# A change to a kernel

A Trainium2 kernel in raw Bass. Each change is traced through the code before it is run; then its result is given, and at the end why.

## The inputs

From the reference program:

~~~python
kernel_name = 'mk_gnn_ffn_d1_gnn_r8_b69f6c'
~~~

The reference program's inputs, by name, type and shape:

~~~text
x: float32 [6250, 256]
src: int32 [106250]
dst: int32 [106250]
edge_attr3_1x1: float32 [106250, 1, 1]
L0_gnn_W: float32 [256, 256]
L0_gnn_w_att_src: float32 [1, 4, 64]
L0_gnn_w_att_dst: float32 [1, 4, 64]
L0_ffn_Wr: float32 [256, 8]
L0_ffn_br: float32 [8]
L0_ffn_W1: float32 [8, 256, 256]
L0_ffn_b1: float32 [8, 256]
L0_ffn_g1: float32 [8, 256]
L0_ffn_be1: float32 [8, 256]
L0_ffn_m1: float32 [8, 256]
L0_ffn_v1: float32 [8, 256]
L0_ffn_W2: float32 [8, 256, 256]
L0_ffn_b2: float32 [8, 256]
L0_ffn_g2: float32 [8, 256]
L0_ffn_be2: float32 [8, 256]
L0_ffn_m2: float32 [8, 256]
L0_ffn_v2: float32 [8, 256]
L0_ffn_Wo: float32 [8, 256, 256]
L0_ffn_bo: float32 [8, 256]
~~~

## The kernel

This version passes the check below. Parts that the changes do not touch are left out, as marked.

~~~python
from contextlib import ExitStack
import concourse.bass as bass
from concourse import mybir
ALU = mybir.AluOpType
ACT = mybir.ActivationFunctionType
AX = mybir.AxisListType
F32 = mybir.dt.float32
I32 = mybir.dt.int32
U32 = mybir.dt.uint32
F32R = mybir.dt.float32r
BF16 = mybir.dt.bfloat16
P = 128
NT = 125
D = 256
KC = D // P
H = 4
DH = D // H
ROW = D + H
ROWX = ROW + H
TE = 18
WIN = P * TE
TH = TE * H
EX = 8
SLOPE = 0.2
LN_EPS = 1e-5
BN_EPS = 1e-3
BIG = 1e37
TINY = 1e-30
RING = 2
LOW_AT = 12
NORMS = 4
SLOTS = 4
WINS = 4
FROM = 7
BEHIND = ((2, 1, 1, 0), (1, 1, 1, 0), (1, 1, 2, 0), (3, 1, 2, 1), (1, 1, 2, 1), (1, 1, 2, 1), (1, 1, 2, 1), (1, 1, 1, 0))
SEG = 2 * H
ROWS_CUT = ((0, 112), (112, NT))
TS = TE + 1
CHUNKS = 4
TC = TE // 2
PARTS = 3
X_GROUPS = (0, 1, 2, 4, 6, 9, 12, 15, 18, 21, 25)
X_AFTER = {0: 5, 3: 6, 6: 7, 9: 8, 12: 9}
FT = 3
class Pair:
    def __init__(self, n):
        self.n, self.half, self.par = n, n // 2, n % 2
        self.win = n % WINS
    def begins(self, d):
        return self.n < d
    def within(self, count):
        return self.n < count
    def tile(self, u):
        return self.n * 2 + u
    def slot(self, u):
        return self.tile(u) % SLOTS
    def __add__(self, d):
        return Pair(self.n + d)
def over_pairs(lo, hi, body):
    for n in range(lo, hi):
        body(Pair(n))
def over_stages(pairs, first, body):
    first(Pair(0))
    for n in range(-1, pairs):
        body(*(Pair(n + d) if 0 <= n + d < pairs else None for d in range(3)))
class Plan:
    def __init__(self, sums, place=1, bounds=3, new=1, rows=3, onehots=None, residuals=None, products=None, passes=(), low=(), turn=7):
        self.sums, self.place, self.bounds, self.new, self.rows, self.onehots = sums, place, bounds, new, rows, onehots
        self.residuals, self.passes, self.low, self.turn = residuals, passes, low, turn
        self.products = products or {s - 1: chunks for s, chunks in sums.items()}
    def begins(self, s):
        return [(k, tiles) for k, (r, tiles) in enumerate(self.passes) if r == s]
    def ends(self, s):
        return self.begins(s - 1)
    def weighs(self, s):
        if not self.ends(s) or self.begins(s):
            return []
        return (self.ends(s - 1) if self.begins(s - 1) else []) + self.ends(s)
ALL = tuple(range(CHUNKS))
FOUR = {3: (0,), 4: (1,), 5: (2,), 6: (3,)}
NEXT = {4: (0,), 5: (1,), 7: (2, 3)}
SPLIT = {1: (0,), 2: (1,), 4: (2,), 5: (3,)}
NONE = Plan({}, onehots={}, residuals={})
STEADY = Plan(FOUR, new=2, onehots=NEXT, residuals={6: (0, 1)}, passes=((0, (0, 1)),), low=ALL)
PLANS = {0: Plan({2: (0,), 3: (1,), 6: (2,), 7: (3,)}, place=2, new=6, rows=6, onehots={3: (0, 1), 8: (2, 3)},
# ... lines 86 to 94 left out
def plan_of(g):
    return PLANS.get(g.n, STEADY) if g is not None else NONE
def lows(g, c):
    return sum(len(plan_of(Pair(n)).low) for n in range(g.n)) + sum(k < c for k in plan_of(g).low)
def last_low(g, c):
    for order in reversed(range(g.n * CHUNKS + c)):
        if order % CHUNKS in plan_of(Pair(order // CHUNKS)).low:
            return order + 1
    return None
def found(g, k):
    return sum(len(plan_of(Pair(n)).passes) for n in range(g.n)) + k + 1
def before(f, s, steps):
    return (f, s - steps) if s >= steps else (f + -1, s - steps + EX)
class Chain:
    def __init__(self, eng, sem):
        self.eng, self.sem, self.base, self.count = eng, sem, 0, 0
    def start(self, base):
        self.base, self.count = base, 0
    def did(self, ins):
        ins.then_inc(self.sem, 1)
        self.count += 1
    def settle(self, alone=None):
        self.eng.wait_ge(self.sem, self.base + self.count)
        if alone is not None:
            self.eng.sem_inc(alone, 1)
def gnn_ffn_kernel(nc, x, src, dst, dist, W, att_src, att_dst, Wr, br, W1, b1, g1, be1, m1, v1, W2, b2, g2, be2,
                   m2, v2, Wo, bo, out):
    N = x.shape[0]
    E = src.shape[0]
    TILES = N // NT
    NP = TILES // 2
    EB = E // NT
    assert NP * 2 * NT == N and EB * NT == E and TILES + 1 <= P and NP >= 4
    EPAD = (-(E + WIN)) % P
    PADDED = E + WIN + EPAD
    with ExitStack() as ctx:
        def sb(name, shape, dt=F32):
            return ctx.enter_context(nc.sbuf_tensor(name, shape, dt))
        def bank(name):
            return ctx.enter_context(nc.psum_tensor(name, [P, 512], F32))
        def sem(name):
            return ctx.enter_context(nc.semaphore(name))
        table = nc.dram_tensor("table", [N, ROW], F32, kind="Internal").ap()
        src_pad = nc.dram_tensor("src_pad", [PADDED], I32, kind="Internal").ap()
        dst_pad = nc.dram_tensor("dst_pad", [PADDED + P], I32, kind="Internal").ap()
        dist_pad = nc.dram_tensor("dist_pad", [PADDED], F32, kind="Internal").ap()
        dst_low = nc.dram_tensor("dst_low", [PADDED], BF16, kind="Internal").ap()
# ... lines 142 to 156 left out
        pad_low = sb("pad_low", [P, TE], BF16)
        w1 = sb("w1", [P, EX * KC, D])
        w2 = sb("w2", [P, EX * KC, D])
        wo = sb("wo", [P, EX * KC, D])
        wr = sb("wr", [P, KC, EX])
        br_all = sb("br_all", [P, EX])
# ... lines 163 to 176 left out
        dist_win = sb("dist_win", [P, WINS, 2, TE])
        x_res = sb("x_res", [P, RING, 2, D])
        bounds = sb("bounds", [P, 2, 2, H])
        logit = sb("logit", [P, 2, SEG, TS])
        esrc, peak = logit[:, 0, :, :], logit[:, 1, :, :]
        prefix, suffix = sb("prefix", [P, SEG, TS]), sb("suffix", [P, SEG, TS])
        reset = sb("reset", [P, SEG * TS + 1])
        bound_row = sb("bound_row", [SEG, 2, P])
        row_reset, row_new = sb("row_reset", [SEG, 2 * P]), sb("row_new", [SEG, P - 1])
        row_max = sb("row_max", [SEG, 2 * P])
        ed = sb("ed", [P, SEG, TE])
        z = sb("z", [P, 2, SEG * TE])
        lz = z[:, 0, :].rearrange("p (s t) -> p s t", s=SEG)
        rden = sb("rden", [P, 2, H])
        stats = sb("stats", [P, 2, 6])
        mv = sb("mv", [P, 2, 2])
        std = sb("std", [P, 2])
        rstd = sb("rstd", [P, 2])
        t_mv = sb("t_mv", [P, NORMS, 2, 2])
        t_root = sb("t_root", [P, NORMS, 2])
        xn = sb("xn", [P, 2, D])
        x1 = sb("x1", [P, RING, 2, D])
        xT = sb("xT", [P, RING, KC, 2, NT])
        logit_r = sb("logit_r", [P, 2, EX])
        rsub = sb("rsub", [P, 2, EX])
        rexp = sb("rexp", [P, 2, EX])
        rmax = sb("rmax", [P, 2])
        rsum = sb("rsum", [P, 2])
        rinv = sb("rinv", [P, 2])
        gate = sb("gate", [P, RING, 2, EX])
        gate_t = sb("gate_t", [4 * EX, 2, NT], F32R)
        gate_parts = sb("gate_parts", [P, 2, 4, EX], F32R)
        h1 = sb("h1", [P, 2, KC, 2, NT])
        h2 = sb("h2", [P, 2, KC, 2, NT])
        bankA, bankB, bankC = bank("bankA"), bank("bankB"), bank("bankC")
        wgt = bankC[:, 512 - 2 * TH:512].rearrange("p (t h) -> p t h", h=H)
        rel = bankC[:, 256:256 + RING * 2 * TE].rearrange("p (r u t) -> p r u t", r=RING, u=2)
        bankE = [bank("bankE0"), bank("bankE1")]
        bankH1, bankH2, bankY = bank("bankH1"), bank("bankH2"), bank("bankY")
        attn_in, small_in, pads_src = sem("attn_in"), sem("small_in"), sem("pads_src")
        weights_in = sem("weights_in")
        consts = sem("consts")
        dve_step = sem("dve_step")
        fills = sem("fills")
        wx_ready, bn_turned, bn_sum, bn_root, bn_ready = (
            sem("wx_ready"), sem("bn_turned"), sem("bn_sum"), sem("bn_root"), sem("bn_ready"))
        t_x = [sem(f"t_x{i}") for i in range(len(X_GROUPS) - 1)]
        t_var, t_std, t_norm, t_turned, t_xT, t_ft, t_rows = (
            sem("t_var"), sem("t_std"), sem("t_norm"), sem("t_turned"), sem("t_xT"), sem("t_ft"), sem("t_rows"))
        t_kept = sem("t_kept")
        t_stored = [sem(f"t_stored{i}") for i in range(FT)]
        p_all, p_in, p_first, p_coarse, p_block, p_fetched, p_row, p_flag, p_ready = (
            sem("p_all"), sem("p_in"), sem("p_first"), sem("p_coarse"), sem("p_block"), sem("p_fetched"), sem("p_row"),
            sem("p_flag"), sem("p_ready"))
        setup_done = sem("setup_done")
        passed = sem("passed")
        win_in = [sem(f"win_in{i}") for i in range(WINS)]
        x_in = [sem("x_in0"), sem("x_in1")]
        dst_low_in = [sem("dst_low_in0"), sem("dst_low_in1")]
        win_first, low_first = sem("win_first"), sem("low_first")
        low_ready, low_stored = sem("low_ready"), sem("low_stored")
        rows_in = [sem(f"rows_in{i}") for i in range(SLOTS)]
        rel_ready = sem("rel_ready")
        bounds_turned, bounds_kept = sem("bounds_turned"), sem("bounds_kept")
        runs_ready, runs_turned, carry_ready, carry_back = (
            sem("runs_ready"), sem("runs_turned"), sem("carry_ready"), sem("carry_back"))
        onehot_ready, onehotT_ready, edge_done, ed_ready, parts_ready = (
            sem("onehot_ready"), sem("onehotT_ready"), sem("edge_done"), sem("ed_ready"), sem("parts_ready"))
        logit_ready, ex_ready, msg_ready, hi_ready, lo_ready, agg_done = (
            sem("logit_ready"), sem("ex_ready"), sem("msg_ready"), sem("hi_ready"), sem("lo_ready"), sem("agg_done"))
        var_ready, std_ready, xn_ready, xT_done, xT_ready = (
            sem("var_ready"), sem("std_ready"), sem("xn_ready"), sem("xT_done"), sem("xT_ready"))
        route_done, rsub_ready, rexp_ready, gate_ready, gateT_done, gateT_kept = (
            sem("route_done"), sem("rsub_ready"), sem("rexp_ready"), sem("gate_ready"), sem("gateT_done"),
            sem("gateT_kept"))
        bo_ready = sem("bo_ready")
        bias_done, bias_added = sem("bias_done"), sem("bias_added")
        h1_done, h1_kept, h2_done, h2_kept, y_done, y_added = (
            sem("h1_done"), sem("h1_kept"), sem("h2_done"), sem("h2_kept"), sem("y_done"), sem("y_added"))
        out_stored = [sem("out_stored0"), sem("out_stored1")]
        table2 = nc.dram_tensor("table2", [N, ROW], F32, kind="Internal").ap()
        CH = -(-E // P)
# ... lines 259 to 282 left out
        MAX_STEPS, SUM_STEPS, TILE_STEPS = 3, 5, 5
        def general(eng, path):
            eng.wait_ge(p_ready, 1)
            flag = eng.value_load(plan_i[0:1, P:P + 1], min_val=0, max_val=2 * P)
            with eng.If(flag > 0):
                path()
# ... lines 289 to 295 left out
        XALL = SLOTS * TE * ROW - (NP - 2) * 2 * D
        x_all = setup[:, XALL:SLOTS * TE * ROW]
        taken = 0
        def area(size):
            nonlocal taken
            taken += size
            assert taken <= XALL
            return setup[:, taken - size:taken]
# ... lines 304 to 316 left out
        J = TILES + 1
# ... lines 318 to 325 left out
        PER_WIN = 16 * 6
        PER_ROWS = 16 * TE
        def load_x(eng, k):
            lo, hi = X_GROUPS[k:k + 2]
            for p0, p1 in ROWS_CUT:
                if hi <= 2:
                    target = x_first[p0:p1, lo, :, :]
                else:
                    target = x_all[p0:p1, (lo - 2) * 2 * D:(hi - 2) * 2 * D].rearrange("p (k d) -> p k d", d=D)
                eng.dma_start(target, x.rearrange("(k p) d -> p k d", p=NT)[p0:p1, lo * 2:hi * 2, :]).then_inc(t_x[k], 16)
        def load_window(eng, g):
            for u in range(2):
                first = eng.value_load(plan_i[0:1, bass.ds(g.tile(u), 1)], min_val=0, max_val=E)
                for buf, dram, off in ((src_win, src_pad.bitcast(U32), 0), (dst_win, dst_pad, 1), (dist_win, dist_pad, 0)):
                    eng.dma_start(buf[:, g.win, u, :], dram[bass.ds(first + off, WIN)].rearrange("(p t) -> p t", t=TE)
                                  ).then_inc(win_first if g.begins(1) else win_in[g.win], 16)
        def window_here(eng, g):
            if g.begins(1):
                eng.wait_ge(win_first, PER_WIN)
            else:
                eng.wait_ge(win_in[g.win], (g.n // WINS + (g.win > 0)) * PER_WIN)
        def load_low(eng, a, u):
            first = eng.value_load(plan_i[0:1, bass.ds(a.tile(u), 1)], min_val=0, max_val=E)
            eng.dma_start(onehot_t[:, u, :], dst_low[bass.ds(first, WIN)].rearrange("(a t) -> a t", a=1).broadcast_to([P, WIN])
                          ).then_inc(low_first if a.begins(1) else dst_low_in[u], 16)
        @block.sync
        def _(sp):
            for k in range(4):
                load_x(sp, k)
            for p0, p1 in ROWS_CUT:
                sp.dma_start(dst_all[p0:p1, :], dst.rearrange("(a b) -> a b", a=NT)[p0:p1, :]).then_inc(p_all, 16)
            load_x(sp, 4)
            def store_rows(g):
                sp.wait_ge(t_kept, g.n * 2 + 2)
                for p0, p1 in ROWS_CUT:
                    sp.dma_start(table_pairs[g.n, p0:p1], ft_rows[p0:p1, g.n % FT, :, :]).then_inc(t_stored[g.n % FT], 16)
                if g.n in X_AFTER:
                    load_x(sp, X_AFTER[g.n])
            over_pairs(0, LOW_AT, store_rows)
            sp.wait_ge(low_ready, 1)
            for p0, p1 in ROWS_CUT:
                sp.dma_start(dst_low[0:E].rearrange("(a b) -> a b", a=NT)[p0:p1, :], dst_bf[p0:p1, :]).then_inc(low_stored, 16)
            sp.dma_start(dst_low[E:E + WIN].rearrange("(a b) -> a b", a=P), pad_low[:, :]).then_inc(low_stored, 16)
            over_pairs(LOW_AT, NP, store_rows)
            def load_weights():
                for buf, dram in ((w1, W1), (w2, W2), (wo, Wo)):
                    for q in range(4):
                        sp.dma_start(buf[:, q * 4:q * 4 + 4, :], dram.rearrange("e (c k) n -> k (e c) n", k=P)[:, q * 4:q * 4 + 4, :]
                                     ).then_inc(weights_in, 16)
            def all_stored(eng):
                for r in range(FT):
                    eng.wait_ge(t_stored[r], 32 * len(range(r, NP, FT)))
            def path():
                all_stored(sp)
                sp.wait_ge(low_stored, 48)
                sp.nop().then_inc(table_ready, 1)
                sp.sem_inc(res_free, 1)
                with sp.Fori(0, TILES) as j:
                    sp.wait_ge(res_ready, j + 1)
                    sp.dma_start(table2[bass.ds(j * NT, NT), :], gp_res[0:NT, :]).then_inc(res_stored, 16)
                    sp.wait_ge(res_stored, j * 16 + 16)
                    sp.sem_inc(res_free, 1)
                sp.wait_ge(sum_free, TILES * CH + 1)
                sp.dma_start(table.rearrange("(a b) c -> a (b c)", a=NT), table2.rearrange("(a b) c -> a (b c)", a=NT)).then_inc(gp_tables, 16)
                sp.dma_start(src_pad[0:N].rearrange("(p j) -> p j", p=NT), ids_i[0:NT, :]).then_inc(gp_tables, 16)
                sp.dma_start(dst_pad[1:1 + N].rearrange("(p j) -> p j", p=NT), ids_i[0:NT, :]).then_inc(gp_tables, 16)
                sp.dma_start(dst_pad[1 + N:1 + N + WIN].rearrange("(a b) -> a b", a=P), neg_fill[:, 0:TE]).then_inc(gp_tables, 16)
                sp.dma_start(dist_pad[0:N].rearrange("(p j) -> p j", p=NT), ones[0:NT, 0:TILES]).then_inc(gp_tables, 16)
                sp.dma_start(dst_low[0:N].rearrange("(p j) -> p j", p=NT), ids_low[0:NT, :]).then_inc(gp_tables, 16)
                sp.dma_start(dst_low[N:N + WIN].rearrange("(a b) -> a b", a=P), pad_low[:, :]).then_inc(gp_tables, 16)
                sp.wait_ge(gp_tables, 16 * 7)
                sp.wait_ge(gp_plan, 1)
                sp.nop().then_inc(setup_done, 1)
            general(sp, path)
            def load_res(g):
                sp.dma_start(x_res[0:NT, g.par, :, :], x_pairs[g.n]).then_inc(x_in[g.par], 16)
            def load_dst_low(a, u):
                sp.wait_ge(edge_done, a.tile(u) - 1)
                load_low(sp, a, u)
            def store(f):
                sp.wait_ge(y_added, f.n * EX + EX)
                sp.dma_start(out_pairs[f.n], x1[0:NT, f.par, :, :]).then_inc(out_stored[f.par], 16)
            for n in range(1, WINS):
                load_window(sp, Pair(n))
            load_res(Pair(0))
            load_res(Pair(1))
            def first(a):
                load_dst_low(a + 1, 0)
                load_dst_low(a + 1, 1)
                load_weights()
            def body(f, g, a):
                if f is not None and not f.begins(1):
                    store(f + -1)
                if g is not None and (g + WINS).within(NP):
                    sp.wait_ge(msg_ready, g.n * CHUNKS + (3 if len(plan_of(g).passes) > 1 else 1))
                    load_window(sp, g + WINS)
                if a is not None and (a + 1).within(NP):
                    load_dst_low(a + 1, 0)
                if g is not None and (g + 2).within(NP):
                    sp.wait_ge(xn_ready, g.n * 2 + 2)
                    load_res(g + 2)
                if a is not None and (a + 1).within(NP):
                    load_dst_low(a + 1, 1)
            over_stages(NP, first, body)
# ... lines 430 to 433 left out
        def _(pool):
# ... lines 435 to 506 left out
            def released(events):
                return [(sem, count) if r == 0 else None for sem, count, rows in events for r in range(rows)]
            def stage(f, behind):
                done = (f + 1) * CHUNKS
                for step, rows in enumerate(behind):
                    done += len(plan_of(Pair(f + 1)).sums.get(step, ()))
                    for sem, count, r in zip((h1_done, h2_done, y_done, agg_done),
                                             (f * EX + step + 1, f * EX + step, f * EX + step - 1, done), rows):
                        if r:
                            yield sem, count, r
            DENSE = 11
            full = ((2, 1, 1, 0), (1, 2, 1, 0), (1, 2, 1, 0), (3, 1, 2, 1), (1, 1, 2, 1), (1, 1, 2, 1), (1, 1, 2, 1), (1, 2, 1, 0))
            early = [None] * (TE + 5) + released((
                (runs_turned, 1, 2), (carry_back, 1, 5), (msg_ready, 1, 1), (agg_done, 1, 2), (agg_done, 2, 6),
                (runs_turned, 2, 2), (carry_back, 2, 5), (msg_ready, 3, 1), (agg_done, 3, 2), (agg_done, 4, 3), (xT_done, 1, 2),
                *stage(0, ((2, 0, 0, 0), (2, 2, 0, 0), (2, 1, 2, 0), (3, 1, 2, 1), (1, 1, 2, 1), (2, 1, 2, 0), (1, 1, 4, 1), (2, 1, 2, 0))),
                *stage(1, ((2, 1, 1, 0), (1, 2, 1, 0), (1, 2, 1, 0), (3, 1, 2, 1), (1, 1, 2, 1), (1, 1, 3, 2), (1, 1, 2, 1), (1, 2, 1, 0))),
                *(event for f in range(2, DENSE - 3) for event in stage(f, full)), *stage(DENSE - 3, full[:FROM])))
            assert len(early) >= DENSE * 2 * TE
            def pace(g, row):
                if g.n < DENSE:
                    event = early[g.n * 2 * TE + row]
                    if event is not None:
                        pool.wait_ge(*event)
                    return
                f, step, kind, r = Pair(g.n - 3), FROM, 0, row
                while r >= BEHIND[step % EX][kind]:
                    r -= BEHIND[step % EX][kind]
                    step, kind = (step, kind + 1) if kind < 3 else (step + 1, 0)
                f, step = f + step // EX, step % EX
                if r:
# ... lines 538 to 543 left out
                elif kind == 2:
                    pool.wait_ge(y_done, at - 1)
                else:
                    pool.wait_ge(agg_done, (f.n + 1) * CHUNKS + step - 2)
            def gather(g):
# ... lines 549 to 563 left out
        def _(pe):
            pe.wait_ge(consts, 10)
            t_bank = (bankE, [bankB, bankY])
            def turn_x(g):
                pe.wait_ge(t_norm, g.n * 2 + 2)
                if not g.begins(1):
                    pe.wait_ge(t_xT, g.n)
                for u in range(2):
                    for c in range(KC):
                        mm = pe.transpose(bankA[:, (u * KC + c) * NT:(u * KC + c + 1) * NT],
                                          xnt[0:NT, g.par, u, c * P:(c + 1) * P], ident[0:NT, 0:NT])
                mm.then_inc(t_turned, 1)
            def project(g):
                pe.wait_ge(t_xT, g.n + 1)
                if not g.begins(2):
                    pe.wait_ge(t_rows, (g.n - 1) * 2)
                for u in range(2):
                    for c in range(KC):
                        mm = pe.matmul(t_bank[g.par][u][0:NT, 0:ROWX], xT[:, g.par, c, u, :], wx[:, c, :],
                                       start=(c == 0), stop=(c == KC - 1))
                    mm.then_inc(t_ft, 1)
# ... lines 585 to 605 left out
            def turn_bounds(f, a):
                pe.wait_ge(rel_ready, a.n + 1)
                if f is not None:
                    pe.wait_ge(gateT_kept, f.n + 1)
                for k in range(2):
                    mm = pe.transpose((bankH1 if a.begins(1) else bankA)[0:SEG, k * P:(k + 1) * P], bounds[:, k, :, :].rearrange("p u h -> p (u h)"), ident[:, :])
                mm.then_inc(bounds_turned, 1)
            def turn_runs(a, k):
                pe.wait_ge(runs_ready, found(a, k))
                pe.transpose(bankC[0:SEG, 0:P], prefix[:, :, TE - 1], ident[:, :])
                pe.transpose(bankC[0:SEG, P:2 * P], suffix[:, :, 0], ident[:, :]).then_inc(runs_turned, 1)
            def turn_carry(a, k):
                pe.wait_ge(carry_ready, found(a, k))
                for way in range(2):
                    mm = pe.transpose(bankC[:, way * SEG:(way + 1) * SEG], row_max[:, way * P:(way + 1) * P], ident[0:SEG, 0:SEG])
                mm.then_inc(carry_back, 1)
            def to_edges(a):
                if a.begins(1):
                    pe.wait_ge(parts_ready, 1)
                else:
                    pe.wait_ge(ed_ready, a.n)
                for u in range(2):
                    pe.wait_ge(onehotT_ready, a.tile(u) + 1)
                    for t in range(TE):
                        mm = pe.matmul(bankB[:, 0:PARTS * SEG * TE].rearrange("p (k s t) -> p k s t", k=PARTS, t=TE)[:, :, u * H:(u + 1) * H, t],
                                       onehot_t[0:NT, u, t:WIN:TE], edst_parts[0:NT, :, a.tile(u) * H:(a.tile(u) + 1) * H],
# ... lines 632 to 653 left out
            def stay_busy(g, times):
                if g.begins(1):
                    for _ in range(times):
                        pe.matmul(bankY[0:NT, 0:NT], ident[0:NT, 0:NT], iota[0:NT, :], start=True, stop=True)
            def turn_x1(g):
                pe.wait_ge(xn_ready, g.n * 2 + 2)
                if (g + 1).within(NP):
                    pe.wait_ge(bounds_kept, g.n + 2)
                for u in range(2):
                    for c in range(KC):
                        mm = pe.transpose(bankA[:, (c * 2 + u) * NT:(c * 2 + u + 1) * NT],
                                          xn[0:NT, u, c * P:(c + 1) * P], ident[0:NT, 0:NT])
                mm.then_inc(xT_done, 1)
                stay_busy(g, 4)
            def route(g):
                pe.wait_ge(xT_ready, g.n + 1)
                for u in range(2):
                    for c in range(KC):
                        mm = pe.matmul(bankA[0:NT, u * EX:(u + 1) * EX], xT[:, g.par, c, u, :], wr[:, c, :],
                                       start=(c == 0), stop=(c == KC - 1))
                mm.then_inc(route_done, 1)
            def turn_gate(f):
                pe.wait_ge(gate_ready, f.n + 1)
                for u in range(2):
                    mm = pe.transpose(bankA[0:4 * EX, 256 + u * NT:256 + (u + 1) * NT],
                                      gate_parts[0:NT, u, :, :].rearrange("n k e -> n (k e)").bitcast(F32), ident[0:NT, 0:NT])
                mm.then_inc(gateT_done, 1)
            def out_bias(f):
                pe.wait_ge(gateT_kept, f.n + 1)
                if f.begins(1):
                    pe.wait_ge(bo_ready, 1)
                for u in range(2):
                    mm = pe.matmul(bankE[u][0:NT, 0:D], gate_t[:, u, :], bo_rows[:, :], start=True, stop=True)
                mm.then_inc(bias_done, 1)
            def layer(weights, e, operand, target, between):
                for hc in range(KC):
                    for c in range(KC):
                        mm = pe.matmul(target[:, hc * 2 * NT:(hc + 1) * 2 * NT],
                                       weights[:, e * KC + c, hc * P:(hc + 1) * P], operand(c),
                                       start=(c == 0), stop=(c == KC - 1))
                        if hc * KC + c < KC * KC - 1:
                            between()
                return mm
            def layer1(f, e, between):
                if e or not f.begins(1):
                    pe.wait_ge(h1_kept, f.n * EX + e)
                if e == 0:
                    pe.wait_ge(xT_ready, f.n + 1)
                    if f.begins(1):
                        pe.wait_ge(weights_in, 16 * 12)
                layer(w1, e, lambda c: xT[:, f.par, c, :, :].rearrange("p u n -> p (u n)"), bankH1, between).then_inc(h1_done, 1)
            def layer2(f, e, between):
                pe.wait_ge(h1_kept, f.n * EX + e + 1)
                if e or not f.begins(1):
                    pe.wait_ge(h2_kept, f.n * EX + e)
                layer(w2, e, lambda c: h1[:, e % 2, c, :, :].rearrange("p u n -> p (u n)"), bankH2, between).then_inc(h2_done, 1)
            def layer3(f, e, between):
                pe.wait_ge(h2_kept, f.n * EX + e + 1)
                if e or not f.begins(1):
                    pe.wait_ge(y_added, f.n * EX + e)
                for u in range(2):
                    for c in range(KC):
                        mm = pe.matmul(bankY[0:NT, u * D:(u + 1) * D], h2[:, e % 2, c, u, :], wo[:, e * KC + c, :],
                                       start=(c == 0), stop=(c == KC - 1))
                        if u * KC + c < 2 * KC - 1:
                            between()
                mm.then_inc(y_done, 1)
            def nothing():
                pass
            def first(a):
                turn_bounds(None, a)
                for pair in (a, a + 1):
                    for _ in to_edges(pair):
                        pass
            def body(f, g, a):
                small = to_edges(a) if f is not None and a is not None else iter(())
                plan = plan_of(g)
                for s in range(EX + 1):
                    run = f is not None and s < EX
                    if run:
                        layer1(f, s, nothing)
                        if s == 0:
                            route(f)
                        if s == 2:
                            out_bias(f)
                    for k, tiles in plan.ends(s):
                        turn_carry(g, k)
                        stay_busy(g, 12)
                    if a is not None and s == plan.bounds:
                        turn_bounds(f, a)
                        for _ in small:
                            pass
                    if run and (s >= 1 or not f.begins(1)):
                        layer2(*before(f, s, 1), nothing)
                    if run and s == 1:
                        turn_gate(f)
                    if g is not None and s == plan.turn:
                        turn_x1(g)
                    if run and (s >= 2 or not f.begins(1)):
                        layer3(*before(f, s, 2), nothing)
                    if g is not None:
                        for c in plan.sums.get(s, ()):
                            aggregate(g, c)
                            if c % 2:
                                stay_busy(g, 8 if c < 2 else 14)
                    for k, tiles in plan.begins(s):
                        turn_runs(g, k)
# ... lines 761 to 782 left out
        def _(act):
# ... lines 784 to 788 left out
            def root(g):
                act.wait_ge(t_var, g.n + 1)
                act.activation(t_root[0:NT, g.n % NORMS, :], t_mv[0:NT, g.n % NORMS, :, 1], ACT.Sqrt, bias=eps_ln[0:NT, :]).then_inc(t_std, 1)
            def keep_xT(g):
                act.wait_ge(t_turned, g.n + 1)
                if not g.begins(2):
                    act.wait_ge(t_ft, g.n * 2 - 2)
                act.activation(xT[:, g.par, :, :, :].rearrange("p c u n -> p u c n"),
                               bankA[:, 0:2 * KC * NT].rearrange("p (u c n) -> p u c n", u=2, c=KC),
                               ACT.Copy).then_inc(t_xT, 1)
            def keep_rows(g):
                act.wait_ge(t_ft, g.n * 2 + 2)
                if not g.begins(FT):
                    act.wait_ge(t_stored[g.n % FT], g.n // FT * 32)
                for u in range(2):
                    act.activation(ft_rows[0:NT, g.n % FT, u, :], t_bank[g.par][u][0:NT, 0:ROW], ACT.Copy).then_inc(t_kept, 1)
                    act.activation(edst[0:NT, bass.ds(g.n * 2 + u, 1), :].rearrange("p a h -> p (a h)"),
                                   t_bank[g.par][u][0:NT, ROW:ROWX], ACT.Copy).then_inc(t_rows, 1)
# ... lines 807 to 809 left out
            def turn(g):
                root(g)
                if not g.begins(3):
                    keep_xT(g + -2)
                if not g.begins(3):
                    keep_rows(g + -3)
                if g.n == 16:
                    act.wait_ge(bn_sum, 1)
                    act.activation(bn_cols[:, :, 4, :], bn_cols[:, :, 4, :], ACT.Sqrt).then_inc(bn_root, 1)
# ... lines 819 to 823 left out
            def keep_bounds(a):
                act.wait_ge(bounds_turned, a.n + 1)
                act.activation(bound_row[:].rearrange("r k e -> r (k e)"), (bankH1 if a.begins(1) else bankA)[0:SEG, 0:2 * P], ACT.Copy).then_inc(bounds_kept, 1)
            def keep_high(g, c):
                act.wait_ge(msg_ready, g.n * CHUNKS + c + 1)
                if last_low(g, c) is not None:
                    act.wait_ge(agg_done, last_low(g, c))
                cols = (c % 2) * TC
                act.activation(msg_hi[:], gath[:, g.slot(c // 2), cols:cols + TC, :], ACT.Copy).then_inc(hi_ready, 1)
            def exp_logits(g, k, tiles):
                act.wait_ge(logit_ready, found(g, k))
                for u in tiles:
                    ins = act.activation(gath[:, g.slot(u), :, D:ROW], lz[:, u * H:(u + 1) * H, :].rearrange("p h t -> p t h"), ACT.Exp)
                ins.then_inc(ex_ready, 1)
            def root1(g, u):
                act.wait_ge(var_ready, g.n * 2 + u + 1)
                act.activation(std[0:NT, u:u + 1], mv[0:NT, u, 1:2], ACT.Sqrt, bias=eps_ln[0:NT, :]).then_inc(std_ready, 1)
            def keep_x1T(g):
                act.wait_ge(xT_done, g.n + 1)
                act.activation(xT[:, g.par, :, :, :].rearrange("p c u n -> p (c u n)"), bankA[:, 0:2 * KC * NT], ACT.Copy).then_inc(xT_ready, 1)
            def exp_route(f):
                act.wait_ge(rsub_ready, f.n + 1)
                act.activation(rexp[0:NT, :, :], rsub[0:NT, :, :], ACT.Exp).then_inc(rexp_ready, 1)
            def keep_gate(f):
                act.wait_ge(gateT_done, f.n + 1)
                act.activation(gate_t[:].rearrange("e u n -> e (u n)"), bankA[0:4 * EX, 256:256 + 2 * NT], ACT.Copy).then_inc(gateT_kept, 1)
            def relu(f, e, l, done, target, source):
                act.wait_ge(done, f.n * EX + e + 1)
                kept = h1_kept if l == 0 else h2_kept
                for hc in range(KC):
                    ins = act.activation(target[:, e % 2, hc, :, :].rearrange("p u n -> p (u n)"),
                                         source[:, hc * 2 * NT:(hc + 1) * 2 * NT], ACT.Relu,
                                         bias=bn_shift[:, l, e * KC + hc:e * KC + hc + 1],
                                         scale=bn_scale[:, l, e * KC + hc:e * KC + hc + 1])
                ins.then_inc(kept, 1)
            def relu1(f, e):
                if e >= 2 or not f.begins(1):
                    act.wait_ge(h2_done, f.n * EX + e - 1)
                relu(f, e, 0, h1_done, h1, bankH1)
            def relu2(f, e):
                if e >= 2 or not f.begins(1):
                    act.wait_ge(y_done, f.n * EX + e - 1)
                relu(f, e, 1, h2_done, h2, bankH2)
            def first(a):
                keep_bounds(a)
            def body(f, g, a):
                plan = plan_of(g)
                for s in range(EX + 1):
                    run = f is not None and s < EX
                    if run:
                        relu1(f, s)
                    if run and s == 0:
                        exp_route(f)
                    if a is not None and s == plan.bounds:
                        keep_bounds(a)
                    if g is not None and s == max(plan.residuals):
                        root1(g, 0)
                        if f is None:
                            root1(g, 1)
                    if g is not None and s == plan.turn:
                        keep_x1T(g)
                    if run and (s >= 1 or not f.begins(1)):
                        relu2(*before(f, s, 1))
                    if f is not None and g is not None and s == max(plan.residuals):
                        root1(g, 1)
                    if run and s == 1:
                        keep_gate(f)
                    for k, tiles in plan.ends(s):
                        exp_logits(g, k, tiles)
                    if g is not None:
                        for c in plan.sums.get(s + 1, ()):
                            if c in plan.low:
                                keep_high(g, c)
            def path():
                with act.Fori(0, TILES) as j:
                    with act.Fori(0, CH) as i:
                        act.wait_ge(sum_logit, j * CH + i + 1)
                        act.activation(gp_rows[:, D:ROW], gp_l, ACT.Exp).then_inc(sum_ex, 1)
# ... lines 902 to 906 left out
        def _(dve):
# ... lines 908 to 922 left out
            def x_of(g, u):
                if g.begins(2):
                    return x_first[0:NT, g.par, u, :]
                return x_all[0:NT, bass.ds((g.n - 2) * 2 * D + u * D, D)]
            def moments(g):
                if not g.begins(1):
                    dve.wait_ge(t_var, g.n)
                dve.wait_ge(t_x[max(k for k in range(len(X_GROUPS)) if X_GROUPS[k] <= g.n)], 32)
                for u in range(2):
                    ins = dve.bn_stats(stats[0:NT, u, :], x_of(g, u))
                own.did(ins)
                own.settle()
                for u in range(2):
                    ins = dve.bn_aggr(t_mv[0:NT, g.n % NORMS, u, :], stats[0:NT, u, :])
                ins.then_inc(t_var, 1)
            def norm(g):
                dve.wait_ge(t_std, g.n + 1)
                own.did(dve.reciprocal(t_root[0:NT, g.n % NORMS, :], t_root[0:NT, g.n % NORMS, :]))
                own.settle()
                if not g.begins(2):
                    dve.wait_ge(t_turned, g.n - 1)
                for u in range(2):
                    dve.tensor_scalar(xnt[0:NT, g.par, u, :], x_of(g, u), t_mv[0:NT, g.n % NORMS, u, 0:1],
                                      t_root[0:NT, g.n % NORMS, u:u + 1], ALU.subtract, ALU.mult).then_inc(t_norm, 1)
            def normalise(g):
                moments(g)
                norm(g + -2)
            def attention(k):
                for c in range(KC):
                    own.did(dve.tensor_tensor(att_prod, wx[:, c, 0:D], att[:, k, :], ALU.mult))
                    own.settle()
                    ins = dve.tensor_reduce(wx[:, c, D + k * H:D + (k + 1) * H],
                                            att_prod.rearrange("p (h c) -> p h c", h=H), AX.X, ALU.add)
                    if c == KC - 1 and k == 1:
                        ins.then_inc(wx_ready, 1)
                    else:
                        own.did(ins)
                        own.settle()
# ... lines 961 to 1045 left out
            def normalise_and_plan(g):
                normalise(g)
                aside(g.n)
# ... lines 1049 to 1124 left out
            def place(a):
                window_here(dve, a)
                here = rel[:, a.par, :, :]
                for u in range(2):
                    own.did(dve.tensor_scalar(here[:, u, :], dst_win[:, a.win, u, :], base[:, a.tile(u):a.tile(u) + 1], None, ALU.subtract))
                own.settle()
                dve.tensor_copy(bounds[:], here[:, :, 0:TE:TE - 1].rearrange("p u k -> p k u").unsqueeze(3).broadcast_to([P, 2, 2, H])
                                ).then_inc(rel_ready, 1)
            def new_runs(a):
                new = suffix[:].rearrange("p s t -> p (s t)")[:, 0:2 * (TE - 1)].rearrange("p (u t) -> p u t", u=2)
                own.did(dve.tensor_tensor(new, dst_win[:, a.win, :, 1:TE], dst_win[:, a.win, :, 0:TE - 1], ALU.not_equal))
                own.settle()
                own.did(dve.tensor_scalar(reset[:, 0:SEG * TS].rearrange("p (u h t) -> p u h t", u=2, h=H)[:, :, :, 1:TE],
                                          new.unsqueeze(2).broadcast_to([P, 2, H, TE - 1]), -BIG, None, ALU.mult))
            def row_bounds(a):
                dve.wait_ge(bounds_kept, a.n + 1)
                own.did(dve.tensor_tensor(row_reset[:, 1:2 * P - 1].rearrange("r (k e) -> r k e", k=2), bound_row[:, :, 1:P],
                                          bound_row[:, :, 0:P - 1], ALU.not_equal))
                own.did(dve.tensor_tensor(row_new[:], bound_row[:, 0, 1:P], bound_row[:, 1, 0:P - 1], ALU.not_equal))
                own.settle()
                own.did(dve.tensor_scalar(row_reset[:, 1:2 * P - 1], row_reset[:, 1:2 * P - 1], -BIG, None, ALU.mult))
                own.did(dve.tensor_scalar(row_new[:], row_new[:], -BIG, None, ALU.mult))
            def flat(buf):
                return buf.rearrange("p s t -> p (s t)")
            def runs(a, k, tiles):
                for u in tiles:
                    dve.wait_ge(rows_in[a.slot(u)], (a.tile(u) // SLOTS + 1) * PER_ROWS)
                    own.did(dve.tensor_copy(esrc[:, u * H:(u + 1) * H, 0:TE], gath[:, a.slot(u), :, D:ROW].rearrange("p t h -> p h t")))
                own.settle()
                dve.tensor_tensor_scan(flat(prefix[:]), reset[:, 0:SEG * TS], flat(esrc), -BIG, ALU.add, ALU.max)
                dve.tensor_tensor_scan(flat(suffix[:])[:, ::-1], reset[:, 1:SEG * TS + 1][:, ::-1], flat(esrc)[:, ::-1], -BIG, ALU.add, ALU.max
                                       ).then_inc(runs_ready, 1)
            def carries(a, k):
                dve.wait_ge(runs_turned, found(a, k))
                turned = bankC[0:SEG, 0:2 * (P + 1)].rearrange("r (k e) -> r k e", k=2)[:, :, 0:P - 1]
                own.did(dve.tensor_tensor(row_max[:, 1:2 * P - 1].rearrange("r (k e) -> r k e", k=2), turned,
                                          row_new[:].unsqueeze(1).broadcast_to([SEG, 2, P - 1]), ALU.add))
                own.settle()
                dve.tensor_tensor_scan(row_max[:, 0:P], row_reset[:, 0:P], row_max[:, 0:P], -BIG, ALU.add, ALU.max)
                dve.tensor_tensor_scan(row_max[:, P:2 * P][:, ::-1], row_reset[:, P:2 * P][:, ::-1], row_max[:, P:2 * P][:, ::-1], -BIG, ALU.add, ALU.max
                                       ).then_inc(carry_ready, 1)
            def edge_sum(a):
                dve.wait_ge(edge_done, a.n * 2 + 2)
                dve.tensor_reduce(ed[:].rearrange("p s t -> p (s t)"),
                                  bankB[:, 0:PARTS * SEG * TE].rearrange("p (k c) -> p c k", k=PARTS), AX.X, ALU.add).then_inc(ed_ready, 1)
            def make_onehot(a, c):
                u, cols, order = c // 2, (c % 2) * TC, a.n * CHUNKS + c
                if order >= CHUNKS:
                    dve.wait_ge(agg_done, order + 1 - CHUNKS)
                dve.tensor_tensor(onehot[:, c, :, :], iota[:].unsqueeze(1).broadcast_to([P, TC, NT]),
                                  rel[:, a.par, u, cols:cols + TC].unsqueeze(2).broadcast_to([P, TC, NT]), ALU.is_equal).then_inc(onehot_ready, 1)
            def make_onehot_t(g, u):
                if g.begins(1):
                    dve.wait_ge(low_first, 32)
                else:
                    dve.wait_ge(dst_low_in[u], g.n * 16)
                dve.tensor_scalar(onehot_t[0:NT, u, :], onehot_t[0:NT, u, :], node_low[0:NT, g.tile(u):g.tile(u) + 1], None,
                                  ALU.is_equal).then_inc(onehotT_ready, 1)
# ... lines 1183 to 1200 left out
            def weigh(g, k, tiles):
                dve.wait_ge(ex_ready, found(g, k))
                for u in tiles:
                    own.did(dve.tensor_tensor(wgt[:, u * TE:(u + 1) * TE, :], gath[:, g.slot(u), :, D:ROW],
                                              dist_win[:, g.win, u, :].unsqueeze(2).broadcast_to([P, TE, H]), ALU.mult))
                own.settle()
            def messages(g, c):
                u, cols = c // 2, (c % 2) * TC
                rows = gath[:, g.slot(u), cols:cols + TC, 0:D].rearrange("p t (h c) -> p t h c", h=H)
                dve.tensor_tensor(rows, rows, wgt[:, u * TE + cols:u * TE + cols + TC, :].unsqueeze(3).broadcast_to([P, TC, H, DH]),
                                  ALU.mult).then_inc(msg_ready, 1)
            def low_part(g, c):
                dve.wait_ge(hi_ready, lows(g, c) + 1)
                whole = gath[:, g.slot(c // 2), (c % 2) * TC:(c % 2 + 1) * TC, :]
                dve.tensor_tensor(msg_lo[:], whole, msg_hi[:].bitcast(F32), ALU.subtract).then_inc(lo_ready, 1)
# ... lines 1216 to 1233 left out
            def norm1(g, u):
                dve.wait_ge(std_ready, g.n * 2 + u + 1)
                own.did(dve.reciprocal(rstd[0:NT, u:u + 1], std[0:NT, u:u + 1]))
                own.settle()
                dve.tensor_scalar(xn[0:NT, u, :], x1[0:NT, g.par, u, :], mv[0:NT, u, 0:1], rstd[0:NT, u:u + 1],
                                  ALU.subtract, ALU.mult).then_inc(xn_ready, 1)
            def gates(f):
                dve.wait_ge(route_done, f.n + 1)
                r = logit_r[0:NT]
                own.did(dve.tensor_tensor(r, bankA[0:NT, 0:2 * EX].rearrange("n (u e) -> n u e", u=2),
                                          br_all[0:NT, :].unsqueeze(1).broadcast_to([NT, 2, EX]), ALU.add))
                own.settle()
                own.did(dve.tensor_reduce(rmax[0:NT, :], r, AX.X, ALU.max))
                own.settle()
                dve.tensor_tensor(rsub[0:NT], r, rmax[0:NT, :].unsqueeze(2).broadcast_to([NT, 2, EX]), ALU.subtract
                                  ).then_inc(rsub_ready, 1)
# ... lines 1250 to 1262 left out
            def add_bias(f):
                dve.wait_ge(bias_done, f.n + 1)
                for u in range(2):
                    ins = dve.tensor_tensor(x1[0:NT, f.par, u, :], bankE[u][0:NT, 0:D], x1[0:NT, f.par, u, :], ALU.add)
                ins.then_inc(bias_added, 1)
            def add_y(f, e):
                dve.wait_ge(y_done, f.n * EX + e + 1)
                if e == 0:
                    dve.wait_ge(bias_added, f.n + 1)
                else:
                    dve.wait_ge(y_added, f.n * EX + e)
                acc = x1[0:NT, f.par, :, :]
                for u in range(2):
                    ins = dve.scalar_tensor_tensor(acc[:, u, :], bankY[0:NT, u * D:(u + 1) * D], gate[0:NT, f.par, u, e:e + 1],
                                                   acc[:, u, :], ALU.mult, ALU.add)
                ins.then_inc(y_added, 1)
            def edge_parts():
                dve.wait_ge(t_rows, NP * 2)
                own.did(dve.tensor_copy(edst_parts[0:NT, 0, :], edst[0:NT].rearrange("n a h -> n (a h)")))
                own.settle()
                own.did(dve.tensor_tensor(edst_rest[0:NT], edst[0:NT].rearrange("n a h -> n (a h)"), edst_parts[0:NT, 0, :], ALU.subtract))
                own.settle()
                own.did(dve.tensor_copy(edst_parts[0:NT, 1, :], edst_rest[0:NT]))
                own.settle()
                dve.tensor_tensor(edst_parts[0:NT, 2, :], edst_rest[0:NT], edst_parts[0:NT, 1, :], ALU.subtract).then_inc(parts_ready, 1)
            def first(a):
                place(a)
                new_runs(a)
                make_onehot_t(a, 0)
                make_onehot_t(a, 1)
                edge_parts()
                row_bounds(a)
                edge_sum(a)
                for c in range(CHUNKS):
                    make_onehot(a, c)
                make_onehot_t(a + 1, 0)
                make_onehot_t(a + 1, 1)
            def body(f, g, a):
                plan = plan_of(g)
                for s in range(EX + 1):
                    run = f is not None and s < EX
                    if s == 0:
                        for k, tiles in plan.begins(s):
                            runs(g, k, tiles)
                        if g is not None and not g.begins(1):
                            edge_sum(g)
                    for k, tiles in plan.ends(s):
                        carries(g, k)
                    if run and s == 0:
                        gates(f)
                    if run and a is not None and s in (0, 2):
                        make_onehot_t(a, s // 2)
                    if run and s == 0:
# ... lines 1316 to 1319 left out
                    for k, tiles in plan.ends(s):
                        logits(g, k)
                    if a is not None and s == plan.place:
                        place(a)
                    if s > 0:
# ... lines 1325 to 1328 left out
                    if not plan.ends(s):
                        for c in plan.products.get(s, ()):
                            messages(g, c)
                    if a is not None and s == plan.new:
                        new_runs(a)
                    if run and (s >= 2 or not f.begins(1)):
                        add_y(*before(f, s, 2))
                    if 0 in plan.residuals.get(s, ()):
                        residual(g, 0)
                    if a is not None:
                        for c in plan.onehots.get(s, ()):
                            make_onehot(a, c)
                    if 1 in plan.residuals.get(s, ()):
                        residual(g, 1)
                        norm1(g, 0)
                        norm1(g, 1)
                    if a is not None and s == plan.rows:
                        row_bounds(a)
                    for k, tiles in plan.weighs(s):
# ... lines 1348 to 1354 left out
INS = ["x", "src", "dst", "edge_attr3_1x1", "L0_gnn_W", "L0_gnn_w_att_src", "L0_gnn_w_att_dst", "L0_ffn_Wr", "L0_ffn_br",
       "L0_ffn_W1", "L0_ffn_b1", "L0_ffn_g1", "L0_ffn_be1", "L0_ffn_m1", "L0_ffn_v1", "L0_ffn_W2", "L0_ffn_b2",
       "L0_ffn_g2", "L0_ffn_be2", "L0_ffn_m2", "L0_ffn_v2", "L0_ffn_Wo", "L0_ffn_bo"]
def kernel(**inputs):
# ... lines 1359 to 1363 left out
    for name in INS:
        a = np.ascontiguousarray(inputs[name])
        arrays[f"in_{name}"] = a
        args.append(nc.dram_tensor(f"in_{name}", a.shape, mybir.dt.from_np(a.dtype), kind="ExternalInput").ap())
    out = nc.dram_tensor("out", arrays["in_x"].shape, F32, kind="ExternalOutput").ap()
# ... lines 1369 to 1371 left out
~~~

## The check

Each version is built for the chip and then run in the instruction-level simulator with its race detector on. The run must end, and the outputs must be finite and agree with the reference within bounds. A version can fail by a data race, a semaphore race, a deadlock, NaN or inf, wrong values, a read of memory that it has not written, or a refusal by the build. The simulator fills memory that was never written with NaN and refuses most reads of bytes that still belong to an earlier tile. The race detector takes semaphore waits and drains, with what follows from them, as order. Queue order serves between TensorE's matmuls and transposes, except in the row-tile case below; on another engine it does not order a compute instruction's write after an earlier compute instruction's read, whatever the distance. It also counts as data races, when nothing orders them, two engines on one PSUM bank and 32-partition quadrant, reads included; two matmuls from different row tiles of one tiling mode into one bank and quadrant; and two Pool instructions in which different Q7 cores both read or both write the same 16 partitions, the cores being counted from each operand's start partition. A wait on an engine's compute instruction covers its earlier compute instructions. Most reads of SBUF or PSUM bytes last written under another tensor's name are refused, padding included.

## Change 1, to the kernel above

~~~diff
--- before.py
+++ after.py
@@ -214,7 +214,7 @@
         bankE = [bank("bankE0"), bank("bankE1")]
         bankH1, bankH2, bankY = bank("bankH1"), bank("bankH2"), bank("bankY")
         attn_in, small_in, pads_src = sem("attn_in"), sem("small_in"), sem("pads_src")
-        weights_in = sem("weights_in")
+        w1_in, w2_in, wo_in = sem("w1_in"), sem("w2_in"), sem("wo_in")
         consts = sem("consts")
         dve_step = sem("dve_step")
         fills = sem("fills")
@@ -368,10 +368,12 @@
             sp.dma_start(dst_low[E:E + WIN].rearrange("(a b) -> a b", a=P), pad_low[:, :]).then_inc(low_stored, 16)
             over_pairs(LOW_AT, NP, store_rows)
             def load_weights():
-                for buf, dram in ((w1, W1), (w2, W2), (wo, Wo)):
+                for buf, dram, landed in ((w1, W1, w1_in), (w2, W2, w2_in), (wo, Wo, wo_in)):
+                    if buf is not w1:
+                        sp.wait_ge(runs_turned, 2)
                     for q in range(4):
                         sp.dma_start(buf[:, q * 4:q * 4 + 4, :], dram.rearrange("e (c k) n -> k (e c) n", k=P)[:, q * 4:q * 4 + 4, :]
-                                     ).then_inc(weights_in, 16)
+                                     ).then_inc(landed, 16)
             def all_stored(eng):
                 for r in range(FT):
                     eng.wait_ge(t_stored[r], 32 * len(range(r, NP, FT)))
@@ -700,17 +702,21 @@
                 if e == 0:
                     pe.wait_ge(xT_ready, f.n + 1)
                     if f.begins(1):
-                        pe.wait_ge(weights_in, 16 * 12)
+                        pe.wait_ge(w1_in, 16 * 4)
                 layer(w1, e, lambda c: xT[:, f.par, c, :, :].rearrange("p u n -> p (u n)"), bankH1, between).then_inc(h1_done, 1)
             def layer2(f, e, between):
                 pe.wait_ge(h1_kept, f.n * EX + e + 1)
                 if e or not f.begins(1):
                     pe.wait_ge(h2_kept, f.n * EX + e)
+                else:
+                    pe.wait_ge(w2_in, 16 * 4)
                 layer(w2, e, lambda c: h1[:, e % 2, c, :, :].rearrange("p u n -> p (u n)"), bankH2, between).then_inc(h2_done, 1)
             def layer3(f, e, between):
                 pe.wait_ge(h2_kept, f.n * EX + e + 1)
                 if e or not f.begins(1):
                     pe.wait_ge(y_added, f.n * EX + e)
+                else:
+                    pe.wait_ge(wo_in, 16 * 4)
                 for u in range(2):
                     for c in range(KC):
                         mm = pe.matmul(bankY[0:NT, u * D:(u + 1) * D], h2[:, e % 2, c, u, :], wo[:, e * KC + c, :],
~~~

### Trace

**Step 1. The diff, hunk by hunk.**
- Semaphores: `weights_in` is replaced by `w1_in, w2_in, wo_in`, a net gain of two.
- `load_weights` on the sync queue: the same twelve DMAs into `w1`, `w2`, `wo`, now counted on `landed`. A `sp.wait_ge(runs_turned, 2)` is added in front of the `w2` group and the `wo` group.
- `layer1`: for f=0, e=0 the wait becomes `w1_in >= 64` in place of `weights_in >= 192`.
- `layer2`: a new `else` branch waits on `w2_in >= 64`.
- `layer3`: a new `else` branch waits on `wo_in >= 64`.
- No shapes, PSUM banks or indices change.

**Step 2. Semaphore space and names.** Adding up the printed declarations after the change gives about 102. The names declared in left-out lines (`table_ready`, `res_free`, `sum_free`, `gp_tables` and others) add perhaps fifteen to twenty. The Trainium skill's overview gives 256 per NeuronCore, of which some are reserved, so two more should fit. Could a printed line still use `weights_in`? Its uses were the declaration, the `then_inc` and the `layer1` wait, and all three are replaced. Left-out lines cannot be checked for another use.

**Step 3. Counts on the new semaphores.** For each tuple, `for q in range(4)` issues four DMAs of +16, so each semaphore ends at 64. Can a partial set meet the wait? The Trainium skill's DMA page warns that completions of several DMAs on one semaphore mix, so intermediate values name no particular transfer. Here 64 is the full total and nothing else increments these names. The wait therefore passes only when all four quarters have landed. `16 * 4` agrees.

**Step 4. Does every first read of w2 have its wait?** The `else` in `layer2` belongs to `if e or not f.begins(1)`, so it runs only for f=0, e=0. The PE body with f=Pair(0):
- s=0: `layer1(f, 0)`. `layer2` is guarded by `s >= 1 or not f.begins(1)`, so it is skipped.
- s=1: `layer2(*before(f, 1, 1))` is (0, 0), which takes the `else` and waits for 64.
- s=2: `layer2` (0, 1) waits on `h2_kept >= 1`; the weights wait already stands earlier on this same queue.
- Later f, for example f=1, s=0: `before` gives (0, 7), again after it.

All of `w2` (16 blocks) is covered by the one wait, experts 1 to 7 included. The order is by a wait that precedes the later reads on PE.

**Step 5. The same for wo.** `layer3` is guarded by `s >= 2 or not f.begins(1)`; at s=2, `before(f, 2, 2)` is (0, 0) and takes the `else`. No earlier call exists. e=1 follows at s=3. `w1` is first read by `layer1(0, 0)`, behind `w1_in >= 64`. `stay_busy` reads `ident` and `iota`, `out_bias` reads `bo_rows`, `route` reads `wr`; none touches the three weight buffers.

**Step 6. Did the old wait order something else?** A wait on `weights_in` also carried the sync queue's history to PE: `t_kept` up to NP*2, `edge_done` 2, and so on. The question is whether, for instance, `bankY` in `layer3` loses its order against ACT's `keep_rows`, which read `t_bank[1][1]`. `w1` is loaded at the same place as before, after the same sync waits, so `w1_in` carries the same history. Independently, `edge_parts` waits `t_rows >= NP * 2` and increments `parts_ready`, on which `to_edges` waits for pair 0. The order is held.

**Step 7. Can the sync queue block for ever on runs_turned?** The sequence on sync is `load_window` 1 to 3, `load_res` 0 and 1, then `first(Pair(0))`: `load_dst_low(Pair(1), 0)` at `edge_done >= 1`, `load_dst_low(Pair(1), 1)` at `edge_done >= 2`, then the `w1` DMAs, then the new wait. Behind it are queued `w2`, `wo`, and the body with g=0, a=1.

Which `turn_runs` makes the value 2? The passes of PLANS[0] are in left-out lines. The pool list `early` settles it: after 23 empty rows come 2+5+1+2+6 = 16 rows, so `(runs_turned, 2, 2)` sits on rows 39 and 40, which are pair 1's rows (36 to 71). Pair 1's gather thus already waits for the second turn, so the second turn must belong to pair 0 in the passing code. Pair 0 has two passes.

**Step 8. What that second turn needs.** PE: `turn_runs(g, 1)` waits `runs_ready >= 2`. DVE: `runs` waits `rows_in` of slot 1, whose last rows 33 to 35 wait for `agg_done` 2, that is chunks 0 and 1 at s=2 and 3. These need `msg_ready` and the one-hots of pair 0.
- DVE in that body places a=1, whose window 1 was issued before `first`.
- The residual of g=0 needs `x_res`, issued by `load_res(Pair(0))`.
- `make_onehot_t(a + 1, u)` in DVE's `first` needs `dst_low_in` at 16, issued before `load_weights`.
- With f=None, neither `layer1`, `layer2` nor `layer3` runs, so no weights wait stands in front of it on PE.

Nothing there depends on a DMA queued behind the new wait.

**Step 9. What the delay holds back.** The first thing behind the weights is `msg_ready >= 3` for `load_window(Pair(4))`. Message 3 is chunk 2 of pair 0, whose pass already needed the second turn. So the sync queue would have stopped there anyway, and later than the new wait. `load_dst_low(Pair(2), 0)` and `load_res(Pair(2))` follow as before, and they serve the body with f=0. The cycle is closed off.

**Step 10. Is the new wait a semaphore race?** In the printed lines `runs_turned` is raised only by PE's `turn_runs`, in program order, and never cleared. The second `wait_ge(runs_turned, 2)`, before `wo`, passes at once. The `w2` and `wo` writes come later than before on the same queue, behind one more wait, so no earlier user of those bytes loses order. `buf is not w1` compares the handles themselves and skips only the first group.

**Step 11. Forecast.** No fault was found. The riskiest new access is PE's first read of `w2`, possibly long before the late DMA lands; `pe.wait_ge(w2_in, 16 * 4)` at (0, 0) closes it, as the `wo_in` wait does for `wo`. The hang suspicion closes on rows 39 and 40 of `early` together with f=None. A left-out use of `weights_in` is the remaining doubt. The version should pass.

Verdict before the run: it passes the check (chance of passing: 94 in 100).

### Result

The version passed the check. It also gave the right result on a Trainium2 chip.

## Why change 1 passed

A near version failed with a semaphore race:

~~~text
SemaphoreRace: PE (I-6072) waits for semaphore $103 weights_in >= 64, which can be met by SP (I-343) (incremented it to 16), SP (I-344) (incremented it to 32), SP (I-345) (incremented it to 48), SP (I-346) (incremented it to 64) and also by SP (I-353) (incremented it to 144), SP (I-354) (incremented it to 160), SP (I-355) (incremented it to 176), SP (I-356) (incremented it to 192): on hardware the wait may pass after either.
~~~

From that version to this one:

~~~diff
--- before.py
+++ after.py
@@ -215,5 +215,5 @@
         bankH1, bankH2, bankY = bank("bankH1"), bank("bankH2"), bank("bankY")
         attn_in, small_in, pads_src = sem("attn_in"), sem("small_in"), sem("pads_src")
-        weights_in = sem("weights_in")
+        w1_in, w2_in, wo_in = sem("w1_in"), sem("w2_in"), sem("wo_in")
         consts = sem("consts")
         dve_step = sem("dve_step")
@@ -369,10 +369,10 @@
             over_pairs(LOW_AT, NP, store_rows)
             def load_weights():
-                for buf, dram in ((w1, W1), (w2, W2), (wo, Wo)):
+                for buf, dram, landed in ((w1, W1, w1_in), (w2, W2, w2_in), (wo, Wo, wo_in)):
                     if buf is not w1:
                         sp.wait_ge(runs_turned, 2)
                     for q in range(4):
                         sp.dma_start(buf[:, q * 4:q * 4 + 4, :], dram.rearrange("e (c k) n -> k (e c) n", k=P)[:, q * 4:q * 4 + 4, :]
-                                     ).then_inc(weights_in, 16)
+                                     ).then_inc(landed, 16)
             def all_stored(eng):
                 for r in range(FT):
@@ -703,5 +703,5 @@
                     pe.wait_ge(xT_ready, f.n + 1)
                     if f.begins(1):
-                        pe.wait_ge(weights_in, 16 * 4)
+                        pe.wait_ge(w1_in, 16 * 4)
                 layer(w1, e, lambda c: xT[:, f.par, c, :, :].rearrange("p u n -> p (u n)"), bankH1, between).then_inc(h1_done, 1)
             def layer2(f, e, between):
@@ -710,5 +710,5 @@
                     pe.wait_ge(h2_kept, f.n * EX + e)
                 else:
-                    pe.wait_ge(weights_in, 16 * 8)
+                    pe.wait_ge(w2_in, 16 * 4)
                 layer(w2, e, lambda c: h1[:, e % 2, c, :, :].rearrange("p u n -> p (u n)"), bankH2, between).then_inc(h2_done, 1)
             def layer3(f, e, between):
@@ -717,5 +717,5 @@
                     pe.wait_ge(y_added, f.n * EX + e)
                 else:
-                    pe.wait_ge(weights_in, 16 * 12)
+                    pe.wait_ge(wo_in, 16 * 4)
                 for u in range(2):
                     for c in range(KC):
~~~

The place most easily broken is the completion count. The change makes PE start layer 1 once `w1` has landed, while `w2` and `wo` may still be in flight. Each group of four DMAs now increments its own semaphore, and nothing else raises it. `pe.wait_ge(w1_in, 16 * 4)` therefore needs the full total of 64 and can be met only by `w1`'s four transfers. The waits on `w2_in` and `wo_in` work alike, each before PE's first read of that buffer.

The near version kept one `weights_in` and waited for 64, 128 and 192. Its message says that `weights_in >= 64` can be met by I-343 to I-346, which brought it to 64, and also by I-353 to I-356, which brought it to 192. The last four are likely the `wo` DMAs, by their counts. Nothing on SP holds those back until `w1` has landed: `sp.wait_ge(runs_turned, 2)` waits for PE's transposes, not for weights. The rule comes from the message, and the Trainium skill's DMA page agrees: DMAs in flight on one semaphore fill each other's count.

The added `runs_turned` wait does not deadlock, as the passing run shows. With `f` None, PE's body runs no `layer1`, so no weights wait precedes the turns.

The trace in hindsight. The forecast was right. Step 3 decided it: 4 × 16 = 64 is the whole total of each new semaphore, and the cited hazard of shared counts is the one that the near version met. Steps 4 and 5 place each wait before the first read. Recounting found one slip, and it does not touch the verdict: step 9 says that `load_res(Pair(2))` serves the body with f=0, but `over_stages` gives g=2 together with f=1, so only `load_dst_low(Pair(2))` serves the body with f=0. Step 7 infers two passes for pair 0 from rows 39 and 40 of `early`, because PLANS[0]'s passes are left out; the run ending settles that no hang follows. Step 8 leans in part on left-out bodies. The doubt in step 2 about another use of `weights_in` is settled, since the version built and ran.

To carry over. When one wait for a total over several DMAs is split into earlier waits for parts, check that every DMA outside a part that raises the semaphore that part's wait reads, and that the waiting engine has not already waited for, is ordered after that wait or after the part's own increments; otherwise a partial count on a shared semaphore does not name which transfers landed.
